# A change to a kernel

A Trainium2 kernel in raw Bass. Each change is traced through the code before it is run; then its result is given, and at the end why.

## The inputs

From the reference program:

~~~python
kernel_name = 'mk_seq_preln_d2_jaxref_r4_1acac3'
~~~

The reference program's inputs, by name, type and shape:

~~~text
L0_attn_x: float32 [4, 2048, 256]
L0_attn_ln1_w: float32 [256]
L0_attn_mu_r: float32 [256]
L0_attn_mu_k: float32 [256]
L0_attn_mu_v: float32 [256]
L0_attn_mu_w: float32 [256]
L0_attn_mu_g: float32 [256]
L0_attn_Wr: float32 [256, 256]
L0_attn_Wk: float32 [256, 256]
L0_attn_Wv: float32 [256, 256]
L0_attn_Wg: float32 [256, 256]
L0_attn_Wo: float32 [256, 256]
L0_attn_w0: float32 [256]
L0_attn_wA: float32 [256, 64]
L0_attn_wB: float32 [64, 256]
L0_attn_u: float32 [16, 16]
L0_attn_gn_w: float32 [16, 16]
L0_attn_gn_b: float32 [16, 16]
L0_attn_ln2_w: float32 [256]
L0_attn_ffn_w1: float32 [256, 1024]
L0_attn_ffn_w2: float32 [1024, 256]
L0_ffn_shared_up: float32 [2, 128, 256]
L0_ffn_shared_down: float32 [2, 256, 128]
L0_ffn_routed_up: float32 [16, 128, 256]
L0_ffn_routed_down: float32 [16, 256, 128]
L0_ffn_router_w: float32 [16, 256]
L1_attn_W_in: float32 [1024, 256]
L1_attn_W_conv: float32 [512, 1, 4]
L1_attn_b_conv: float32 [512]
L1_attn_W_x: float32 [32, 512]
L1_attn_W_dt: float32 [512, 512]
L1_attn_b_dt: float32 [512]
L1_attn_W_out: float32 [256, 512]
L1_attn_A_log: float32 [512, 16]
L1_attn_D: float32 [512]
L1_ffn_router_w0: float32 [256, 32]
L1_ffn_wg0: float32 [32, 256, 128]
L1_ffn_wu0: float32 [32, 256, 128]
L1_ffn_wd0: float32 [32, 128, 256]
L1_ffn_router_w1: float32 [256, 32]
L1_ffn_wg1: float32 [32, 256, 128]
L1_ffn_wu1: float32 [32, 256, 128]
L1_ffn_wd1: float32 [32, 128, 256]
~~~

## The kernel

This version passes the check below. Parts that the changes do not touch are left out, as marked.

~~~python
from contextlib import ExitStack
import concourse.bass as bass
from concourse import mybir
P = 128
ALU = mybir.AluOpType
ACT = mybir.ActivationFunctionType
F32 = mybir.dt.float32
EPS_LN = 1e-5
EPS_RMS = 1e-6
EPS_GN = 1e-5
LANE_STEP = 8192
A_COLS = ("mu_r", "mu_k", "mu_v", "mu_w", "mu_g", "ln1_w", "ln2_w", "w0", "u")
# ... lines 13 to 16 left out
class Lane:
    def __init__(self, nc, engine, name, stack):
        self.engine = engine
        self.sem = stack.enter_context(nc.semaphore(name))
        self.pause = stack.enter_context(nc.semaphore(name + "_pause"))
# ... lines 22 to 24 left out
    def mark(self, instruction):
        self.count += 1
        instruction.then_inc(self.sem, 1)
        self.last = Mark(self, self.count, self.body)
        return self.last
    def after(self, *marks):
        for m in marks:
            if m is None or m.body != self.body or self.waited.get(m.lane, 0) >= m.ordinal:
                continue
            self.waited[m.lane] = m.ordinal
            self.engine.wait_ge(m.lane.sem, m.lane.base + m.ordinal)
    def after_alone(self, *marks):
        self.after(*marks)
        self.engine.sem_inc(self.pause, 1)
# ... lines 39 to 43 left out
class Lanes:
# ... lines 45 to 52 left out
    def begin(self, index):
# ... lines 54 to 60 left out
        self.sp.engine.sem_inc(self.sp.pause, 1)
# ... lines 62 to 72 left out
        self.freed = [None] * count
    def begin(self):
        self.turn, self.freed = 0, [None] * self.count
# ... lines 76 to 80 left out
        self.freed[i] = "held"
# ... lines 82 to 112 left out
        for _, _, stages in self.streams:
# ... lines 114 to 116 left out
        while any(stages for _, _, stages in self.streams) and not until():
# ... lines 118 to 133 left out
def matmuls(nc, out, pairs):
    for n, (lhsT, rhs) in enumerate(pairs):
# ... lines 136 to 138 left out
def layer0_phase(nc, psum, consts, I, L, sems, x_in, x_out, second_layer):
    C, D, H, DK, LORA, F = 512, 256, 16, 16, 64, 1024
    E, SH, TOP = 16, 2, 4
    KB, TL, HP, FB = D // P, C // P, P // DK, F // P
    NCH = x_in.shape[0] * x_in.shape[1] // C
    HALF = C // 2
    with ExitStack() as st, ExitStack() as scanning:
        sb = lambda name, shape, dt=F32: st.enter_context(nc.sbuf_tensor("a_" + name, shape, dt))
        brief = lambda name, shape, dt=F32: scanning.enter_context(nc.sbuf_tensor("a_" + name, shape, dt, side="right"))
        sem = lambda name: sems.enter_context(nc.semaphore("a_" + name))
        pe, act, dve, pool, sp = L.pe, L.act, L.dve, L.pool, L.sp
        s_load, s_xa, s_vout, s_gout = sem("load"), sem("xa"), sem("vout"), sem("gout")
        s_xb, s_store = ([sem(f"{n}{i}") for i in range(2)] for n in ("xb", "store"))
# ... lines 152 to 156 left out
        W_router, iota = sb("W_router", [P, KB, E]), sb("iota", [P, 32])
# ... lines 158 to 161 left out
        cols = {n: col_pack[:, i, :] for i, n in enumerate(names)}
        ident, neghalf = consts["ident"], consts["neghalf"]
# ... lines 164 to 168 left out
        kv, S, prod = brief("kv", [P, NV, C + 1]), brief("S", [P, NS, C + 1]), brief("prod", [P, NP, C])
        v_rows = nc.dram_tensor("v_rows", (2, D, C), F32).ap()
# ... lines 171 to 182 left out
        lora = sb("lora", [LORA, C])
        gates, gT = sb("gates", [P, TL, E]), lora[0:E, :]
        g_rows = nc.dram_tensor("g_rows", (2, E, C), F32).ap()
        g_rep, s_grep = sb("g_rep", [P, NG, C]), [sem(f"grep{i}") for i in range(NG)]
        small = lambda n: [sb(f"{n}{i}", [P, TL]) for i in range(3)]
        stats, mv = ([sb(f"{n}{i}", [P, TL, w]) for i in range(3)] for n, w in (("stats", 6), ("mv", 2)))
        rstd, shift, ms = small("rstd"), small("shift"), small("ms")
        ln_rstd, ln_shift = small("ln_rstd"), small("ln_shift")
        ssq, eps_gn, eps_rms = sb("ssq", [P, TL]), sb("eps_gn", [P, 1]), sb("eps_rms", [P, 1])
        R = router_buffers(nc, st, "a", 1, E, TOP)
        pairs = [(W[n][:, :, :], I["a_" + n]) for n in ("Wr", "Wk", "Wv", "Wg")]
        pairs += [(wA[:, :, :], I["a_wA"]), (wB[:, :], I["L0_attn_wB"]), (chunk_mask[:, :], I["chunk_mask"]),
                  (ident[:, :], I["ident"]), (col_pack[:, :, :], I["a_cols"]), (same_head[:, :], I["same_head"]), (of_head[:, :], I["of_head"]),
                  (to_value[:, :, :], I["to_value"])]
        later = [(W["Wo"][:, :, :], I["a_Wo"]), (w1[:, :, :], I["a_w1"]), (w2[:, :, :], I["a_w2"]),
                 (W_up[:, :, :, :], I["b_up"]), (W_down[:, :, :], I["b_down"]), (W_router[:, :, :], I["b_router"]), (iota[:, :], I["iota"])]
        loaded = load(nc, s_load, pairs + later)
        nc.vector.memset(neghalf[:, :], -0.5)
        nc.vector.memset(eps_gn[:, :], EPS_GN)
        nc.vector.memset(eps_rms[:, :], EPS_RMS)
        assert EPS_GN == EPS_LN
# ... lines 204 to 216 left out
        OB, EB, FD, G = 0, Banks(psum, 2, 2), Banks(psum, 4, 1), Banks(psum, 5, 3)
        flat = lambda ap: ap.rearrange("p a b -> p (a b)")
        m_done, in_small, now = {}, [], [0]
        def is_done(*names):
            return all(n in m_done for n in names)
        def rest(steps):
            until = now[0] + steps
            for _ in range(3 * steps):
# ... lines 225 to 227 left out
        def normalise(src, i, m_src):
# ... lines 229 to 231 left out
            dve.after_alone(m)
            for t in range(TL):
                m = dve.mark(nc.vector.bn_aggr(mv[i][:, t, :], stats[i][:, t, :]))
            if i:
                yield from rest(1)
                return log_root(rstd[i], mv[i][:, :, 1], eps_gn, m)
            dve.after(m)
            m = dve.mark(nc.vector.tensor_scalar(rstd[i][:, :], mv[i][:, :, 1], EPS_LN, None, ALU.add))
            yield from rest(2)
            return inverse_root(rstd[i], m)
        def log_root(v, square, eps, m):
            act.after(m)
            m = act.mark(nc.scalar.activation(v[:, :], square, ACT.Ln, bias=eps[:, 0:1]))
            act.after(m)
            return act.mark(nc.scalar.activation(v[:, :], v[:, :], ACT.Exp, scale=-0.5))
        def inverse_root(v, m):
            pool.after(m)
            return pool.mark(nc.gpsimd.tensor_tensor(v[:, :], v[:, :], neghalf[:, 0:TL], ALU.pow))
        def shifted(i, scale, m):
            dve.after(m)
            return dve.mark(nc.vector.scalar_tensor_tensor(out=shift[i][:, :], in0=mv[i][:, :, 0], scalar=-1.0, in1=scale, op0=ALU.mult, op1=ALU.mult))
        def scaled(dst, src, scale, bias):
            for t in range(TL):
                if bias is None:
                    m = act.mark(nc.scalar.activation(dst[:, t, :], src[:, t, :], ACT.Copy, scale=scale[:, t:t + 1]))
                else:
                    m = act.mark(nc.scalar.activation(dst[:, t, :], src[:, t, :], ACT.Identity, scale=scale[:, t:t + 1], bias=bias[:, t:t + 1]))
            return m
        def transposed(src, dst, m_src, scale=None):
# ... lines 261 to 280 left out
        def load_xb(c):
# ... lines 282 to 284 left out
            nc.sync.dma_start(xb[slot][:, :, :], chunk_of(chunks_in, c)).then_inc(s_xb[slot], 16)
        def before(c):
# ... lines 287 to 341 left out
            scanned = m_done.get(("scanned", c - 2), [])
# ... lines 343 to 456 left out
        def attention_out(c):
# ... lines 458 to 464 left out
            products = []
# ... lines 466 to 477 left out
            act.engine.wait_ge(s_xb[slot], 16 * (c // 2) + 16)
# ... lines 479 to 482 left out
            for half, (i, bank, m) in enumerate(products):
                dve.after(m, m_x1)
                part = flat(x1[:, 2 * half:2 * half + 2, :])
# ... lines 486 to 509 left out
        def feed_forward(c):
# ... lines 511 to 513 left out
            for half in range(2):
# ... lines 515 to 543 left out
                part = flat(xb[slot][:, 2 * half:2 * half + 2, :])
                FD.freed[j] = m_done["mid", c, half] = dve.mark(nc.vector.tensor_tensor(part, part, sums, ALU.add))
        def expert_inputs(c):
# ... lines 547 to 569 left out
            prob, others = R["prob"], R["chosen"]
            dve.after(m)
            m = dve.mark(nc.vector.tensor_reduce(R["peak"][:, :], bank[:, 0:TL * E].rearrange("p (t e) -> p t e", e=E), mybir.AxisListType.X, ALU.max, negate=True))
# ... lines 573 to 592 left out
            m = dve.mark(nc.vector.tensor_tensor(gates[:, :, :], gates[:, :, :], R["total"][:, :].unsqueeze(2).broadcast_to([P, TL, E]), ALU.mult))
# ... lines 594 to 621 left out
        def experts(c):
# ... lines 623 to 627 left out
            NE = SH + E
# ... lines 629 to 665 left out
            for half, (i, bank) in enumerate(banks):
                part = flat(xb_[:, 2 * half:2 * half + 2, :])
# ... lines 668 to 685 left out
        def scans(chunks):
            m_kv, m_scan, m_prod, m_sum, m_kept, m_start = ({} for _ in range(6))
            total = len(chunks) * steps
# ... lines 689 to 691 left out
            def fetch_channel(g, s, c):
# ... lines 693 to 695 left out
                rows = v_rows[c % 2, at:at + HP, :]
                nc.sync.dma_start(kv[:, g % NV, 1:C + 1], rows.unsqueeze(1).broadcast_to([HP, DK, C])).then_inc(s_vrep[g % NV], 16)
            for g in range(total + 7):
# ... lines 699 to 757 left out
                if g < total:
# ... lines 759 to 763 left out
                    while main and Columns.sent < target:
                        sent = Columns.sent
                        for _ in range(3):
# ... lines 767 to 773 left out
        def stages(c):
            def prepare():
                main, chain, inputs, ahead = [], [], [], []
                if c >= 1:
                    main.append(block_work(c - 2 if c >= 2 else None, c - 1))
                    chain.append(attention_out(c - 1))
                    inputs.append(expert_inputs(c - 1))
                if c + 1 < NCH:
                    ahead.append(before(c + 1))
# ... lines 783 to 790 left out
        left.streams[0][2].extend([block_work(last - 1, last), experts(last)])
        left.streams[1][2].append(attention_out(last))
        left.streams[2][2].append(expert_inputs(last))
# ... lines 794 to 796 left out
        def wait_stored(engine, chunks=None):
            for slot in range(2):
                engine.wait_ge(s_store[slot], 16 * (NCH // 2 if chunks is None else len(range(slot, chunks, 2))))
        left.streams[3][2].append(second_layer(wait_stored, [m_done["o free bank", last, kb] for kb in range(KB)]))
        left.drain()
    return EB.freed[0]
def layer1_phase(nc, psum, consts, I, L, sems, Z, route_of, x_in, x_out):
    C, D, E, N, KC = 512, 256, 512, 16, 4
    KB, EB, TL, NCH = D // P, E // P, C // P, x_in.shape[0] // C
    PER_SEQ = 4
    NE, GR, TOP, EX = Z.ne, Z.GROUPS, Z.TOP, Z.EXPERTS
    AX = mybir.AxisListType.X
    with ExitStack() as st, ExitStack() as early:
        sb = lambda name, shape, dt=F32: st.enter_context(nc.sbuf_tensor("c_" + name, shape, dt))
        soon = lambda name, shape, dt=F32: early.enter_context(nc.sbuf_tensor("c_" + name, shape, dt, side="right"))
        sem = lambda name: sems.enter_context(nc.semaphore("c_" + name))
        pe, act, dve, pool, sp = L.pe, L.act, L.dve, L.pool, L.sp
        s_load, s_rest, s_xa, s_xb, s_store, s_bout = (sem(n) for n in ("load", "rest", "xa", "xb", "store", "bout"))
        ident, neghalf = consts["ident"], consts["neghalf"]
        norm = [None, None]
        small = lambda place, i: {n: place(f"{n}{i}", [P, TL, *w]) for n, w in (("stats", [6]), ("mv", [2]), ("rstd", []), ("shift", []))}
        wait_stored, bank_marks = yield
        dead = L.so_far()
        W_in, W_dt = soon("W_in", [P, KB, 2 * E]), soon("W_dt", [P, EB, E])
        W_B = soon("W_B", [P, EB, N])
        col_pack = soon("cols", [P, EB, N + KC + 3])
        A = col_pack[:, :, 0:N]
        conv_w = col_pack[:, :, N:N + KC]
        b_conv, b_dt, skip = (col_pack[:, :, N + KC + i:N + KC + i + 1] for i in range(3))
        taps, skip_diag = soon("taps", [P, EB, KC, P]), soon("skip_diag", [P, EB, P])
        xs, dt, dtx = ([soon(f"{n}0", [P, EB, C])] for n in ("xs", "dt", "dtx"))
        gate = [soon("gate0", [P, TL, E])]
        xa, xT = soon("xa", [P, TL, D]), soon("xT", [P, KB, C])
# ... lines 830 to 835 stand in the diff
        s_sorted = [sem(f"sorted{i}") for i in range(2)]
        NR, NX, DA, ND = 8, 6, 3, 3
        chunks = lambda ap: ap.rearrange("(c t p) d -> p c t d", p=P, t=TL)
        chunks_in, chunks_out = chunks(x_in), chunks(x_out)
        chunk_of = lambda view, c: view[:, c, :, :]
        flat = lambda ap: ap.rearrange("p a b -> p (a b)")
        G, YB = Banks(psum, 0, 3), 6
        G.freed = [*bank_marks, "held"]
        per_chunk = 16 * TL * Z.picks
        m_done = {}
        def is_done(*names):
            return all(n in m_done for n in names)
        LAG, POOL_LAG = 2, 5
        def pause(n):
            for _ in range(n):
                yield
        def normalise(src, dst, buf, m_src, m_free):
            stats, mv, rstd, shift = (buf[n] for n in ("stats", "mv", "rstd", "shift"))
            dve.after(*m_src)
            for t in range(TL):
                m = dve.mark(nc.vector.bn_stats(stats[:, t, :], src[:, t, :]))
# ... lines 857 to 868 stand in the diff
            act.after(m, *m_free)
            for t in range(TL):
                m = act.mark(nc.scalar.activation(dst[:, t, 0:D], src[:, t, :], ACT.Identity, scale=rstd[:, t:t + 1], bias=shift[:, t:t + 1]))
                if t % 2:
                    yield
            return m
        def transposed(src, dst, blocks, m_src, m_free):
            marks, held = [], []
            for kb in range(blocks + LAG):
                if kb >= LAG:
                    i, bank, m = held[kb - LAG]
                    act.after(m, *m_free)
                    m = G.freed[i] = act.mark(nc.scalar.copy(dst[:, kb - LAG, :], bank))
                    marks.append(m)
                if kb < blocks:
                    i, bank = yield from G.claim(pe)
                    pe.after(m_src)
                    for t in range(TL):
                        m = nc.tensor.transpose(bank[:, t * P:(t + 1) * P], src[:, t, kb * P:(kb + 1) * P], ident[:, :])
                    held.append((i, bank, pe.mark(m)))
# ... lines 889 to 893 left out
        def load_xb(c):
            if c >= 1:
                sp.engine.wait_ge(s_store, c * 16)
                sp.after(m_done["xb free", c - 1])
            nc.sync.dma_start(xb[:, :, :], chunk_of(chunks_in, c)).then_inc(s_xb, 16)
        def opening():
            sp.after(*dead)
# ... lines 901 to 908 stand in the diff
            dve.after(m)
            dve.mark(nc.vector.tensor_scalar(A, A, -1.0, None, ALU.mult))
            for e in range(EB):
                for j in range(KC):
                    dve.mark(nc.vector.tensor_scalar(taps[:, e, j, :], ident[:, :], conv_w[:, e, j:j + 1], None, ALU.mult))
                m = dve.mark(nc.vector.tensor_scalar(skip_diag[:, e, :], ident[:, :], skip[:, e, :], None, ALU.mult))
# ... lines 915 to 918 left out
        def before(c):
            slot = c % 2
            xs_, dt_, dtx_, gate_ = xs[slot], dt[slot], dtx[slot], gate[slot]
# ... lines 922 to 933 left out
            else:
                act.after(m_conv, m_done["pre", c - 1])
                m_halo = act.mark(nc.scalar.copy(pre[:, :, 0:KC - 1], pre[:, :, C:C + KC - 1]))
            scanned = m_done.get(("scanned", c - 2), [])
            while c >= 2 and not scanned:
                yield
                scanned = m_done.get(("scanned", c - 2), [])
            m_xs, m_gate = {}, {}
            def inner(e0):
                pair, held = (e0, e0 + 1), []
                for e in pair:
# ... lines 945 to 947 left out
                    held.append((e, i, bank, m))
# ... lines 949 to 951 left out
                for e, i, bank, m in held:
                    act.after(m, m_halo)
                    m_in[e] = m_done["pre", c] = G.freed[i] = act.mark(nc.scalar.copy(pre[:, e, KC - 1:KC - 1 + C], bank))
                    yield
                held = []
                for e in pair:
# ... lines 958 to 964 left out
                    held.append((e, i, bank, m))
                    yield
                yield
                for e, i, bank, m in held:
                    act.after(m, *scanned)
                    m_xs[e] = G.freed[i] = act.mark(nc.scalar.activation(xs_[:, e, :], bank, ACT.Silu, bias=b_conv[:, e, :]))
# ... lines 971 to 976 left out
            def gates(t0):
                held = []
                for t in (t0, t0 + 1):
# ... lines 980 to 982 left out
                    held.append((t, i, bank, m))
                    yield
                yield
                for t, i, bank, m in held:
                    act.after(m, *y_marks)
                    m_gate[t] = G.freed[i] = act.mark(nc.scalar.activation(gate_[:, t, :], bank, ACT.Silu))
# ... lines 989 to 993 left out
            yield from pause(LAG)
            act.after(m, m_done.get(("tmp free", 1)))
            m = G.freed[i] = act.mark(nc.scalar.copy(B, bank[0:N, :]))
# ... lines 997 to 1001 left out
            def step_size(e):
                i, bank = yield from G.claim(pe)
                for k in range(EB):
                    m = nc.tensor.matmul(bank, W_dt[:, k, e * P:(e + 1) * P], xs_[:, k, :], start=(k == 0), stop=(k == EB - 1))
                    if k == 1:
                        yield
                m = pe.mark(m)
                yield from pause(LAG)
# ... lines 1010 to 1017 stand in the diff
                act.after(m)
# ... lines 1019 to 1026 stand in the diff
            yield
            nc.scalar.preload_act_table_set("natural_log_exp_and_others")
            yield from staggered([step_size(e) for e in range(EB)], 4)
        def staggered(stages, gap):
            running, k = [], 0
            while stages or running:
                if stages and k % gap == 0:
                    running.append(stages.pop(0))
# ... lines 1035 to 1039 left out
        def after_scan(c):
# ... lines 1041 to 1044 left out
            if c == 0:
                for lane in (pe, dve):
                    lane.engine.wait_ge(s_rest, rest_loaded)
            while not is_done(("gated", c, EB - 1)):
                yield
            m = m_done["gated", c, EB - 1]
# ... lines 1051 to 1057 stand in the diff
                for t in range(2):
                    at = (2 * half + t) * P
# ... lines 1060 to 1067 stand in the diff
            yield
            sp.after(m_x)
            nc.sync.dma_start(chunk_of(chunks_out, c), xb[:, :, :]).then_inc(s_store, 16)
            while c >= 2 and not is_done(("sorted", c - 2)):
                yield
            xn_ = route.xn[c % 2]
# ... lines 1074 to 1077 left out
            marks = yield from transposed(xn_, yT, KB, m_xn, [])
            m_done["xn free", c] = marks[-1]
            yield
            pe.after(*marks)
            m = yield from router(nc, L, G, yT, W_router, R, iota, GR, EX, TOP, LAG)
            chosen = R["chosen"][:, :, :].rearrange("p (t g) e -> p t (g e)", t=TL)
# ... lines 1084 to 1090 stand in the diff
            for t in range(TL):
                dve.after(m)
                m = dve.mark(nc.vector.tensor_tensor(ahead[:, t + 1, :], ahead[:, t, :], chosen[:, t, :], ALU.add))
            m_done["ahead"] = m
            yield
            i, bank = yield from G.claim(pe)
            pe.after(m)
            ranks = bank[:, 0:TL * NE]
            if c == NCH - 1:
                j, counts = yield from G.claim(pe)
                m_all = pe.mark(matmuls(nc, counts[:, 0:NE], [(ones[:, :], ahead[:, TL, :])]))
            m_rank = m_done["yT free", c] = pe.mark(matmuls(nc, ranks, [(tri[:, :], R["chosen"][:, :, :].rearrange("p r e -> p (r e)")),
                                                                       (ones[:, :], ahead[:, 0:TL, :].rearrange("p t e -> p (t e)"))]))
            yield from pause(LAG)
            dve.after(m_rank)
            if c == NCH - 1:
                dve.after(m_all)
                m = G.freed[j] = dve.mark(nc.vector.tensor_scalar(over[:, :], counts[:, 0:NE], float(Z.room), None, ALU.is_gt))
                dve.after(m)
                for g in range(GR):
                    mine = slice(g * EX, (g + 1) * EX)
                    m = dve.mark(nc.vector.tensor_tensor_scan(route.to_annex[:, mine], ones[:, 0:EX], over[:, mine], 0.0, ALU.mult, ALU.add))
                dve.after(m)
                m = dve.mark(nc.vector.tensor_scalar(route.to_annex[:, :], route.to_annex[:, :], float(Z.annex), float(Z.annexes - Z.room - Z.annex), ALU.mult, ALU.add))
                dve.after(m)
                m = dve.mark(nc.vector.tensor_tensor(route.to_annex[:, :], route.to_annex[:, :], route.room[:, :], ALU.subtract))
                dve.after(m)
                m = dve.mark(nc.vector.tensor_tensor(route.to_annex[:, :], route.to_annex[:, :], over[:, :], ALU.mult))
                moved = R["prob"][:, :, :].rearrange("p (t g) e -> p t (g e)", t=TL)
# ... lines 1120 to 1123 left out
                m = dve.mark(nc.vector.tensor_tensor(moved, moved, route.to_annex[:, :].unsqueeze(1).broadcast_to([P, TL, NE]), ALU.mult))
                dve.after(m)
                m = dve.mark(nc.vector.tensor_tensor(moved, moved, in_bank, ALU.add))
                dve.after(m)
                ranks = moved.rearrange("p t e -> p (t e)")
            m = G.freed[i] = dve.mark(nc.vector.tensor_tensor(
                at_pick[:, :, :, :], R["onehot"][:, :, :, :],
                ranks.rearrange("p (r e) -> p r e", e=EX).unsqueeze(2).broadcast_to([P, TL * GR, TOP, EX]), ALU.mult))
            yield
            dve.after(m)
            m = dve.mark(nc.vector.tensor_reduce(flat(place[:, :, :, :].rearrange("p t g k -> p t (g k)")), at_pick[:, :, :, :].rearrange("p r s e -> p (r s) e"), AX, ALU.add))
            dve.after(m)
            m = dve.mark(nc.vector.scalar_tensor_tensor(out=place[:, :, :, :].rearrange("p t g k -> p (t g) k"), in0=R["index_f"][:, :, :], scalar=float(Z.pitch),
                                                        in1=place[:, :, :, :].rearrange("p t g k -> p (t g) k"), op0=ALU.mult, op1=ALU.add))
            yield
            dve.after(m)
            m_done["placed", c] = [dve.mark(nc.vector.tensor_copy(flat(route.to_row[:, c % 2, :, :]), flat(place[:, :, :, :].rearrange("p t g k -> p t (g k)")))), m_xn]
        def sort_rows(c):
            while not is_done(("placed", c)):
                yield
            yield from pause(POOL_LAG)
            pool.after_alone(*m_done["placed", c])
            for k in range(TOP):
                if k:
                    yield from pause(POOL_LAG)
                    pool.engine.wait_ge(s_sorted[c % 2], c // 2 * per_chunk + per_chunk // TOP)
                    pool.after_alone(pool.mark(nc.gpsimd.tensor_tensor(route.xn[c % 2][:, :, D], route.xn[c % 2][:, :, D], ones[:, 0:TL], ALU.add)))
                for t in range(TL):
                    for g in range(GR):
                        at = g * TOP + k
                        nc.gpsimd.indirect_dma_start(out=route.sorted_rows[g], in_=route.xn[c % 2][:, t, :], in_offset=None,
                                                     out_offset=bass.IndirectOffsetOnAxis(ap=route.to_row[:, c % 2, t, at:at + 1], axis=0),
                                                     bounds_check=Z.rows - 1).then_inc(s_sorted[c % 2], 16)
# ... lines 1157 to 1165 left out
        def scans():
            m_da, m_dbx, m_scan, m_sum, m_kept = ({} for _ in range(5))
            total = NCH * steps
# ... lines 1169 to 1172 left out
            for g in range(total + AHEAD + 4):
# ... lines 1174 to 1200 left out
                if 0 <= q < total:
# ... lines 1202 to 1209 left out
                    m_scan[q] = dve.mark(nc.vector.tensor_tensor_scan(hs[:, q % NR, :], psum[:, DA + q % ND, :], dbx[:, q % NX, :], first, ALU.mult, ALU.add))
                q = g - AHEAD - 1
                if 0 <= q < total:
                    cq, sq = divmod(q, steps)
                    e, n = divmod(sq, N)
                    if n % 4 == 3:
                        act.after(m_scan[q])
                        r = q % NR
                        m_kept[q] = act.mark(nc.scalar.copy(carry[:, e, n - 3:n + 1], hs[:, r - 3:r + 1, C - 1]))
# ... lines 1219 to 1224 left out
                    for t in range(TL):
                        last = nc.tensor.matmul(psum[:, YB + e % 2, t * P:(t + 1) * P], hs[:, q % NR, t * P:(t + 1) * P], ident[:, :],
                                                is_transpose=True, start=False, stop=(n == N - 1 and t == TL - 1), skip_group_check=True)
                    m_sum[q] = pe.mark(last)
                    if sq == steps - 1:
                        m_done["scanned", cq] = [m_dbx[q], m_da[q], m_sum[q]]
                q = g - AHEAD - 4
                if 0 <= q < total and q % N == N - 1:
# ... lines 1233 to 1238 left out
                if g < total:
                    background.pull()
            marks = L.so_far()
            after.append(after_scan(NCH - 1))
            sort.append(sort_rows(NCH - 1))
# ... lines 1244 to 1246 left out
        G.freed[2] = last_bank
# ... lines 1248 to 1251 left out
        route = route_of()
        tri, ones = route.tri, route.ones
        W_out, W_router, iota = sb("W_out", [P, EB, D]), sb("W_router", [P, KB, NE]), sb("iota", [P, 32])
# ... lines 1255 to 1257 left out
        at_pick = sb("at_pick", [P, TL * GR, TOP, EX])
        place, over = sb("place", [P, TL, GR, TOP]), sb("over", [P, NE])
        R = router_buffers(nc, st, "c", GR, EX, TOP)
        gate.append(sb("gate1", [P, TL, E]))
        for buffers, n in ((xs, "xs"), (dt, "dt"), (dtx, "dtx")):
            buffers.append(sb(n + "1", [P, EB, C]))
# ... lines 1264 to 1266 left out
        rest_loaded = load(nc, s_rest, [(W_out[:, :, :], I["c_W_out"]), (W_router[:, :, :], I["d_router"]), (iota[:, :], I["iota"]),
                                        (tri[:, :], I["tri"]), (token_row[:, :], I["token_row"]), (route.room[:, :], I["d_room"])])
        dve.mark(nc.vector.memset(route.ahead[:, TL, :], 0.0))
        dve.mark(nc.vector.memset(ones[:, :], 1.0))
        scanned_out = scans()
        route.ended = s_store, 16 * NCH
        route.sorted = s_sorted, NCH // 2 * per_chunk
        route.scanned = scanned_out
def router(nc, L, G, xT, W_router, R, iota, groups, experts, top, lag=1):
    TL, KB = 4, 2
# ... lines 1277 to 1327 stand in the diff
def router_buffers(nc, st, name, groups, experts, top):
    rows = 4 * groups
    shapes = {"peak": [P, rows], "total": [P, rows], "prob": [P, rows, experts], "best": [P, rows, 8], "index_f": [P, rows, top],
              "onehot": [P, rows, top, experts], "chosen": [P, rows, experts]}
    R = {n: st.enter_context(nc.sbuf_tensor(f"{name}_{n}", s, F32)) for n, s in shapes.items()}
    R["mv"] = st.enter_context(nc.sbuf_tensor(f"{name}_router_mv", [P, 4, 2], F32))
    R["rstd"] = st.enter_context(nc.sbuf_tensor(f"{name}_router_rstd", [P, 4], F32))
    R["index"] = st.enter_context(nc.sbuf_tensor(f"{name}_index", [P, rows, 8], mybir.dt.uint32))
    return R
class SortedExperts:
    GROUPS, EXPERTS, TOP, SLOTS = 2, 32, 2, 128
    def __init__(self, tokens):
        self.picks = self.GROUPS * self.TOP
        self.ne = self.GROUPS * self.EXPERTS
        self.tiles = tokens * self.TOP // self.SLOTS + self.EXPERTS
# ... lines 1343 to 1346 left out
        assert 3 * (self.room + 1) > tokens * self.TOP
        self.zeros = self.annexes + 2 * self.annex
        self.rows = self.zeros + self.SLOTS
        self.width = 256 + 1
        self.results = tokens * self.TOP
class Route:
    def __init__(self, nc, st, tokens, sorted_rows):
        Z = self.sizes = SortedExperts(tokens)
        self.sorted_rows = sorted_rows
        sb = lambda name, shape, dt=F32: st.enter_context(nc.sbuf_tensor("route_" + name, shape, dt))
        self.weights = sb("weights", [P, tokens // P, Z.picks])
        self.room, self.to_annex = sb("room", [P, Z.ne]), sb("to_annex", [P, Z.ne])
        self.xn = [sb(f"xn{i}", [P, 4, Z.width]) for i in range(2)]
        self.to_row = sb("to_row", [P, 2, 4, Z.picks], mybir.dt.int32)
        self.ahead = sb("ahead", [P, 5, Z.ne])
        self.tri, self.ones = sb("tri", [P, P]), sb("ones", [P, P])
def sorted_experts_phase(nc, psum, consts, I, L, sems, route, x_in, results, out):
    Z = route.sizes
    C, D = 512, 256
    KB, TL, TT = D // P, C // P, x_in.shape[0] // P
    PK, NE, E, TOP, GR, SL = Z.picks, Z.ne, Z.EXPERTS, Z.TOP, Z.GROUPS, Z.SLOTS
    NCH, NT = TT // TL, Z.tiles
    I32 = mybir.dt.int32
    WE = (KB + 1) * 2 * P
    weights, ones, before, ident = route.weights, route.ones, route.ahead[:, TL, :], consts["ident"]
    NX, NY, N3, NID, AHEAD = 8, 6, 4, 16, 6
    BLOCK = 4
    with ExitStack() as st:
        sb = lambda name, shape, dt=F32: st.enter_context(nc.sbuf_tensor("d_" + name, shape, dt))
        sem = lambda name: sems.enter_context(nc.semaphore("d_" + name))
# ... lines 1377 to 1380 left out
        s_pad = [sem(f"pad{i}") for i in range(NE // BLOCK)]
        LATE = 8
        PLACES = 2 * E - LATE
        w = st.enter_context(nc.sbuf_tensor("d_w", [P, PLACES * WE], F32, side="right"))
        UNIT = 2 * TOP * D
# ... lines 1386 to 1391 left out
        got = [w[:, at:at + UNIT].rearrange("p (t k d) -> p t k d", t=2, k=TOP) for at in got_at]
# ... lines 1393 to 1397 left out
        counts, free, whole = sb("counts", [NE, 1]), sb("free", [NE, 1]), sb("whole", [NE, 1], I32)
# ... lines 1399 to 1505 left out
        total = GR * NT
# ... lines 1507 to 1513 left out
        def pad(block):
# ... lines 1515 to 1517 left out
            for row in numbers(of_pad, block * BLOCK, nc.sync.engine, Z.rows - SL):
                nc.sync.dma_start(route.sorted_rows[g][bass.ds(row, SL), :], zeros[:, :]).then_inc(s_pad[block], 16)
# ... lines 1520 to 1569 left out
        for s in range(total + 5):
# ... lines 1571 to 1598 left out
            if 0 <= q < total:
# ... lines 1600 to 1620 left out
                m_to[q] = dve.mark(nc.vector.tensor_tensor(to_row[:, i:i + 1], row, is_zero[:, i:i + 1], ALU.add))
                dve.after(m_silu)
                m_h[q] = GU.freed[b] = dve.mark(nc.vector.tensor_tensor(h[:, q % N3, :], h[:, q % N3, :], bank[:, P:2 * P], ALU.mult))
            if s < total and s + AHEAD < total:
                fetch_rows(s + AHEAD)
            q = s - 3
            if 0 <= q < total:
# ... lines 1628 to 1634 left out
                m_y[q] = DN.freed[b] = dve.mark(nc.vector.tensor_copy(ys[:, q % NY, :], bank[:, 0:D]))
# ... lines 1636 to 1657 left out
        for i in range(NX):
            nc.sync.wait_ge(s_x[i], 16 * len(range(i, total, NX)))
        for i in range(NY):
            nc.sync.wait_ge(s_y[i], 16 * len(range(i, total, NY)))
        for i in range(E // BLOCK):
            nc.sync.wait_ge(s_w[i], 32 * GR)
        for i in range(NE // BLOCK):
            nc.sync.wait_ge(s_pad[i], padded(i))
        for i in range(NG1):
            nc.sync.wait_ge(s_got[i], 16 * (got_before(i) + len(range(i, units, NG1))))
        for i in range(NCH):
            nc.sync.wait_ge(s_acc[i], 16)
        nc.sync.wait_ge(s_out, 16 * NCH)
        nc.all_engine_barrier()
def build(nc, I, out):
    with ExitStack() as st:
        T, D = out.shape[0] * out.shape[1], out.shape[2]
        consts = {"ident": st.enter_context(nc.sbuf_tensor("ident", [P, P], F32)),
                  "neghalf": st.enter_context(nc.sbuf_tensor("neghalf", [P, 4], F32))}
        psum = st.enter_context(nc.psum_tensor("psum", [P, 8, 512], F32))
        x2, x3 = (nc.dram_tensor(n, (T, D), F32).ap() for n in ("x2", "x3"))
        sorted_rows = [nc.dram_tensor(f"sorted_rows{g}", (SortedExperts(T).rows, SortedExperts(T).width), F32).ap() for g in range(SortedExperts.GROUPS)]
        results = [nc.dram_tensor(f"results{g}", (SortedExperts(T).results + 16 * P, D), F32).ap() for g in range(SortedExperts.GROUPS)]
        L, sems = Lanes(nc, "all", st), st
        routes = []
        def route_of():
            routes.append(Route(nc, st, T, sorted_rows))
            return routes[0]
        second = layer1_phase(nc, psum, consts, I, L, sems, SortedExperts(T), route_of, x2, x3)
        next(second)
        last_bank = layer0_phase(nc, psum, consts, I, L, sems, I["L0_attn_x"], x2, lambda *given: second.send(given))
        for _ in iter(lambda: next_or_end(second, last_bank), True):
            pass
        sorted_experts_phase(nc, psum, consts, I, L, sems, routes[0], x3, results, out)
# ... lines 1692 to 1697 left out
def shape_constants():
# ... lines 1699 to 1703 left out
    Z = SortedExperts(tokens)
# ... lines 1705 to 1712 left out
    return {"same_head": (p[:, None] % 8 == p[None, :] % 8).astype(np.float32) / dk, "to_value": to_value,
# ... lines 1714 to 1716 left out
            "token_row": (Z.TOP * (p[:, None] + P * np.arange(4)[None, :])).astype(np.float32),
            "iota": np.tile(np.arange(32, dtype=np.float32), (P, 1)), "ident": np.eye(P, dtype=np.float32),
            "chunk_mask": mask.astype(np.float32)}
def value_order():
    import numpy as np
    p = np.arange(P)
    rows = (p % 8) * 16 + (p % 32) // 8 * 4 + p // 32
    return np.concatenate([rows, rows + P])
def by_rows(w):
    return w.reshape(-1, P, w.shape[-1]).transpose(1, 0, 2)
def layouts(i):
# ... lines 1728 to 1736 left out
    c = {n: i["L1_attn_" + n] for n in ("W_in", "W_dt", "W_out", "W_x", "W_conv", "A_log", "b_conv", "b_dt", "D")}
    d["c_W_in"], d["c_W_dt"], d["c_W_out"] = (by_rows(c[n].T) for n in ("W_in", "W_dt", "W_out"))
    d["c_W_B"] = by_rows(c["W_x"][c["W_x"].shape[0] // 2:].T)
    rows = np.concatenate([c["A_log"], c["W_conv"][:, 0, :]] + [c[n][:, None] for n in ("b_conv", "b_dt", "D")], axis=1)
    d["c_cols"] = by_rows(rows)
    experts = []
# ... lines 1743 to 1746 left out
    experts = np.concatenate(experts)
# ... lines 1748 to 1773 left out
~~~

## The check

Each version is built for the chip and then run in the instruction-level simulator with its race detector on. The run must end, and the outputs must be finite and agree with the reference within bounds. A version can fail by a data race, a semaphore race, a deadlock, NaN or inf, wrong values, a read of memory that it has not written, or a refusal by the build. The simulator fills memory that was never written with NaN and refuses most reads of bytes that still belong to an earlier tile.

## Change 1, to the kernel above

~~~diff
--- before.py
+++ after.py
@@ -830,6 +830,7 @@
         pre, tmp = soon("pre", [P, EB, C + KC - 1]), soon("tmp", [P, 2, C])
         B = tmp[0:N, 1, :]
         norm[0] = small(soon, 0)
+        eps = soon("eps", [P, 1])
         NB = 4
         b_rows = nc.dram_tensor("b_rows", (2, N, C), F32).ap()
         s_brep = [sem(f"brep{i}") for i in range(N // NB)]
@@ -857,12 +858,12 @@
             dve.after_alone(m)
             for t in range(TL):
                 m = dve.mark(nc.vector.bn_aggr(mv[:, t, :], stats[:, t, :]))
-            dve.after(m)
-            m = dve.mark(nc.vector.tensor_scalar(rstd[:, :], mv[:, :, 1], EPS_LN, None, ALU.add))
-            yield from pause(POOL_LAG)
-            pool.after(m)
-            m = pool.mark(nc.gpsimd.tensor_tensor(rstd[:, :], rstd[:, :], neghalf[:, 0:TL], ALU.pow))
-            yield
+            yield from pause(LAG)
+            act.after(m)
+            m = act.mark(nc.scalar.activation(rstd[:, :], mv[:, :, 1], ACT.Ln, bias=eps[:, 0:1]))
+            act.after(m)
+            m = act.mark(nc.scalar.activation(rstd[:, :], rstd[:, :], ACT.Exp, scale=-0.5))
+            yield from pause(LAG)
             dve.after(m)
             m = dve.mark(nc.vector.scalar_tensor_tensor(out=shift[:, :], in0=mv[:, :, 0], scalar=-1.0, in1=rstd[:, :], op0=ALU.mult, op1=ALU.mult))
             yield from pause(LAG)
@@ -901,8 +902,11 @@
             loaded = load(nc, s_load, [(W_in[:, :, :], I["c_W_in"]), (col_pack[:, :, :], I["c_cols"]), (W_B[:, :, :], I["c_W_B"]), (W_dt[:, :, :], I["c_W_dt"])])
             wait_stored(sp.engine, 2)
             load_xa(0)
+            dve.after(*dead)
+            m_eps = dve.mark(nc.vector.memset(eps[:, :], EPS_LN))
             yield from pause(12)
             act.engine.wait_ge(s_load, loaded)
+            act.after(m_eps)
             m = act.mark(nc.scalar.activation(A, A, ACT.Exp))
             yield
             dve.engine.wait_ge(s_load, loaded)
@@ -1010,8 +1014,8 @@
                 act.after(m, *scanned, m_done.get(("tmp free", e % 2)))
                 if e == 1:
                     act.engine.wait_ge(s_bout, c * 16 + 16)
-                m_z = act.mark(nc.scalar.activation(dt_[:, e, :], bank, ACT.Identity, bias=b_dt[:, e, :]))
-                m = G.freed[i] = act.mark(nc.scalar.activation(tmp[:, e % 2, :], bank, ACT.Abs, bias=b_dt[:, e, :]))
+                act.mark(nc.scalar.activation(tmp[:, e % 2, :], bank, ACT.Abs, bias=b_dt[:, e, :]))
+                m = m_z = act.mark(nc.scalar.activation(bank, bank, ACT.Identity, bias=b_dt[:, e, :]))
                 yield
                 act.after(m)
                 m = act.mark(nc.scalar.activation(tmp[:, e % 2, :], tmp[:, e % 2, :], ACT.Exp, scale=-1.0))
@@ -1019,8 +1023,9 @@
                 m = act.mark(nc.scalar.activation(tmp[:, e % 2, :], tmp[:, e % 2, :], ACT.Ln, bias=1.0))
                 yield from pause(LAG)
                 dve.after(m, m_z)
-                m = m_done["tmp free", e % 2] = m_done["dt", c, e] = dve.mark(nc.vector.scalar_tensor_tensor(
-                    out=dt_[:, e, :], in0=dt_[:, e, :], scalar=0.0, in1=tmp[:, e % 2, :], op0=ALU.max, op1=ALU.add))
+                dve.after(*scanned)
+                m = G.freed[i] = m_done["tmp free", e % 2] = m_done["dt", c, e] = dve.mark(nc.vector.scalar_tensor_tensor(
+                    out=dt_[:, e, :], in0=bank, scalar=0.0, in1=tmp[:, e % 2, :], op0=ALU.max, op1=ALU.add))
                 yield
                 dve.after(m, *scanned)
                 m_done["dtx", c, e] = dve.mark(nc.vector.tensor_tensor(dtx_[:, e, :], dt_[:, e, :], xs_[:, e, :], ALU.mult))
@@ -1051,7 +1056,7 @@
             y_free = [m_done.get(("yT free", c - 1))]
             marks = m_done["y", c] = yield from transposed(gate[slot], yT, EB, m, y_free)
             yield
-            dve.engine.wait_ge(s_xb, c * 16 + 16)
+            products = []
             for half in range(2):
                 i, bank = yield from G.claim(pe)
                 pe.after(*marks)
@@ -1060,8 +1065,11 @@
                     m = matmuls(nc, bank[:, t * D:(t + 1) * D], [(yT[:, e, at:at + P], W_out[:, e, :]) for e in range(EB)])
                     if t == 0:
                         yield
-                m = pe.mark(m)
-                yield from pause(LAG)
+                products.append((i, bank, pe.mark(m)))
+                yield
+            yield from pause(LAG)
+            dve.engine.wait_ge(s_xb, c * 16 + 16)
+            for half, (i, bank, m) in enumerate(products):
                 dve.after(m)
                 part = flat(xb[:, 2 * half:2 * half + 2, :])
                 m_x = G.freed[i] = dve.mark(nc.vector.tensor_tensor(part, part, bank, ALU.add))
@@ -1084,7 +1092,9 @@
             part = slice(c * TL, (c + 1) * TL)
             dve.after(m_xn)
             dve.mark(nc.vector.tensor_scalar(xn_[:, :, D], token_row[:, :], float(c * C * TOP), None, ALU.add))
-            dve.mark(nc.vector.tensor_scalar(route.weights[:, part, :].rearrange("p t (g k) -> p (t g) k", g=GR), R["best"][:, :, 0:TOP], 0.5, None, ALU.mult))
+            dve.after(m)
+            dve.mark(nc.vector.scalar_tensor_tensor(out=route.weights[:, part, :].rearrange("p t (g k) -> p (t g) k", g=GR), in0=R["best"][:, :, 0:TOP], scalar=0.5,
+                                                    in1=R["total"][:, :].unsqueeze(2).broadcast_to([P, TL * GR, TOP]), op0=ALU.mult, op1=ALU.mult))
             ahead = route.ahead
             dve.after(m, m_done.get("ahead"))
             m = dve.mark(nc.vector.tensor_copy(ahead[:, 0, :], ahead[:, TL, :]))
@@ -1277,51 +1287,45 @@
     NE = groups * experts
     pe, act, dve = L.pe, L.act, L.dve
     rows = TL * groups
+    prob, best = R["prob"], R["best"]
     i, bank = yield from G.claim(pe)
     for t in range(TL):
         m = matmuls(nc, bank[:, t * NE:(t + 1) * NE], [(xT[:, kb, t * P:(t + 1) * P], W_router[:, kb, :]) for kb in range(KB)])
     m = pe.mark(m)
-    for _ in range(lag - 1):
+    scores = bank[:, 0:TL * NE].rearrange("p (r e) -> p r e", e=experts)
+    picks = bank[:, TL * NE:TL * NE + rows * top].rearrange("p (r k) -> p r k", k=top)
+    for _ in range(lag + 1):
+        yield
+    dve.after(m)
+    m = dve.mark(nc.vector.tensor_reduce(R["peak"][:, :], scores, mybir.AxisListType.X, ALU.max))
+    dve.after(m)
+    m = dve.mark(nc.vector.tensor_tensor(prob[:, :, :], scores, R["peak"][:, :].unsqueeze(2).broadcast_to([P, rows, experts]), ALU.subtract))
+    for _ in range(lag):
         yield
     act.after(m)
-    m = act.mark(nc.scalar.copy(R["prob"][:, :, :].rearrange("p r e -> p (r e)"), bank[:, 0:TL * NE]))
-    G.freed[i] = m
+    m = act.mark(nc.scalar.activation(prob[:, :, :], prob[:, :, :], ACT.Exp))
     for _ in range(lag):
         yield
     dve.after(m)
-    m = dve.mark(nc.vector.tensor_reduce(R["peak"][:, :], R["prob"][:, :, :], mybir.AxisListType.X, ALU.max))
-    dve.after(m)
-    m = dve.mark(nc.vector.tensor_tensor(R["prob"][:, :, :], R["prob"][:, :, :], R["peak"][:, :].unsqueeze(2).broadcast_to([P, rows, experts]), ALU.subtract))
-    for _ in range(lag):
-        yield
-    act.after(m)
-    m = act.mark(nc.scalar.activation(R["prob"][:, :, :], R["prob"][:, :, :], ACT.Exp))
-    for _ in range(lag):
-        yield
-    dve.after(m)
-    m = dve.mark(nc.vector.tensor_reduce(R["total"][:, :], R["prob"][:, :, :], mybir.AxisListType.X, ALU.add))
-    dve.after(m)
-    m = dve.mark(nc.vector.reciprocal(R["total"][:, :], R["total"][:, :]))
-    dve.after(m)
-    m = dve.mark(nc.vector.tensor_tensor(R["prob"][:, :, :], R["prob"][:, :, :], R["total"][:, :].unsqueeze(2).broadcast_to([P, rows, experts]), ALU.mult))
+    m_total = dve.mark(nc.vector.tensor_reduce(R["total"][:, :], prob[:, :, :], mybir.AxisListType.X, ALU.add))
+    for r in range(rows):
+        m = dve.mark(nc.vector.max(best[:, r, :], prob[:, r, :]))
+        if r == rows // 2 - 1:
+            yield
     yield
     dve.after_alone(m)
     for r in range(rows):
-        m = dve.mark(nc.vector.max(R["best"][:, r, :], R["prob"][:, r, :]))
+        m = dve.mark(nc.vector.max_index(R["index"][:, r, :], best[:, r, :], prob[:, r, :]))
         if r == rows // 2 - 1:
             yield
     yield
-    dve.after_alone(m)
-    for r in range(rows):
-        m = dve.mark(nc.vector.max_index(R["index"][:, r, :], R["best"][:, r, :], R["prob"][:, r, :]))
-        if r == rows // 2 - 1:
-            yield
-    yield
+    dve.after(m, m_total)
+    m = dve.mark(nc.vector.tensor_copy(picks, R["index"][:, :, 0:top]))
+    dve.mark(nc.vector.tensor_copy(R["index_f"][:, :, :], R["index"][:, :, 0:top]))
+    dve.mark(nc.vector.reciprocal(R["total"][:, :], R["total"][:, :]))
     dve.after(m)
-    m = dve.mark(nc.vector.tensor_copy(R["index_f"][:, :, :], R["index"][:, :, 0:top]))
-    dve.after(m)
-    m = dve.mark(nc.vector.tensor_tensor(R["onehot"][:, :, :, :], iota[:, 0:experts].unsqueeze(1).unsqueeze(1).broadcast_to([P, rows, top, experts]),
-                                         R["index_f"][:, :, :].unsqueeze(3).broadcast_to([P, rows, top, experts]), ALU.is_equal))
+    m = G.freed[i] = dve.mark(nc.vector.tensor_tensor(R["onehot"][:, :, :, :], iota[:, 0:experts].unsqueeze(1).unsqueeze(1).broadcast_to([P, rows, top, experts]),
+                                                      picks.unsqueeze(3).broadcast_to([P, rows, top, experts]), ALU.is_equal))
     dve.after(m)
     yield
     return dve.mark(nc.vector.tensor_reduce(R["chosen"][:, :, :], R["onehot"][:, :, :, :].rearrange("p r s e -> p r e s"), mybir.AxisListType.X, ALU.add))
~~~

### Trace

1. Hunks in order.
 - (a) `eps = soon("eps", [P, 1])`: new 4-byte column in SBUF, right side.
 - (b) layer 1 `normalise`: the DVE add and Pool pow become ACT Ln with `eps` and ACT Exp; touches `mv`, `rstd`.
 - (c) `opening`: a DVE memset of `eps`, and an ACT wait on it.
 - (d) `step_size`: Abs goes first, Identity is written back into the PSUM bank, and DVE reads the bank; `G.freed[i]` moves to DVE.
 - (e) `after_scan`: both output products are issued before either is added; the `s_xb` wait moves down.
 - (f) routing weights: scaled by `R["total"]`.
 - (g) `router`: works from the PSUM bank, leaves `prob` unnormalised, and writes `picks` into the same bank.

2. Space for `eps`. The new tensor is one float per partition, beside buffers such as `W_in` at 2·512·4 = 4096 bytes. Growth is negligible. `early` holds it, as it holds `norm[0]`, and neither is reallocated in the printed lines.

3. Who writes `eps` before its first read? `dve.after(*dead)` comes before the memset, so bytes reused from layer 0's scan buffers are ordered behind every lane's marks up to that point. The marks in `dead` belong to instructions already issued, so this wait cannot depend on a later DVE instruction. In `normalise`, ACT waits on the last `bn_aggr` mark. The DVE semaphore counts one per mark, so if the memset was issued earlier its increment is included. The memset follows `load_xa(0)` without a yield, and `normalise` for chunk 0 needs that load. The code that orders `opening` against `before(0)` is left out, but `act.after(m_eps)` also precedes ACT's first work on A.

4. Layer 1 `normalise`, removed waits: DVE on its own `bn_aggr`, and Pool on the add. The new chain is `act.after(m)` → Ln, `act.after(m)` → Exp, and then the kept `dve.after(m)` before the `shift` operation. Every read after write has a wait. For reuse of a buffer: ACT's Ln overwrites `rstd`, read by an earlier DVE `shift`; that DVE operation has a lower ordinal than the `bn_aggr` waited for. DVE overwrites `shift`, read by earlier ACT Identity operations; those have lower ACT ordinals than the Exp that DVE waits for. `mv` is overwritten by a later `bn_aggr` after DVE has already waited for the Exp behind the Ln that read it. Numerically, exp(-0.5·ln(var + 1e-5)) is the inverse root. The Trainium skill's page on ScalarE activation LUTs gives Exp a loose but small error, 165 ULP measured, and names a set holding both functions.

5. `step_size`, e = 0, then 1. `act.after(m, *scanned, tmp free)` precedes both ACT operations, and e = 1 still waits for `s_bout` before overwriting `tmp[:, 1, :]`, where `B` lives. Abs reads the bank, then Identity writes it in place. Could the write overtake the read? Both are consecutive on ACT with no wait between them, and Identity likely goes through the same elements behind Abs. Neither operation reads what the other writes, so no stale read arises.

6. Does Exp see a finished `tmp`? `m` is now Identity's mark, one above Abs's mark on the same counter, so the wait covers both. Ln follows through `act.after(m)`. DVE waits for `m` and `m_z`, so ACT has left the bank before DVE reads it, and the bank is released at the DVE mark. PE therefore cannot collide with that read. The operation has one PSUM input and one SBUF input, which the one-PSUM-input limit of VectorE permits.

7. `dt_` is now first written by DVE, not ACT. For c = 0 and 1, `scanned` is empty and each slot is fresh. For c = 2, slot 0 is reused, and `dve.after(*scanned)` holds `m_dbx`, `m_da` and `m_sum` of chunk 0's last step. That closes the overwrite. The value max(z, 0) + ln(1 + exp(-|z|)) is unchanged.

8. Can longer bank holding stop the generators? G has three banks. Each `step_size` holds one and claims no second, so two of them drain by themselves. In `after_scan`, half 0 holds one bank while half 1 claims another, and both are then added and freed. The `transposed` calls in that same stream already hold one while claiming one. `router` holds its bank to the one-hot operation and claims nothing meanwhile. With one such after-stream and one pair from `inner` or `gates`, two holders leave a third bank for either to finish. The lines that run `inner` and `gates`, and `claim` itself, are left out, so a three-way hold is not shown.

9. Product adds: each loop trip does `dve.after(m)` with its own stored mark, and `s_xb` is waited for at c·16 + 16 before either touches `xb`. Bank columns are 2·256 = 512 floats, exactly one bank. `m_x` ends as half 1's mark, so the store wait includes half 0.

10. `router` sizes: NE = 64, so scores fill columns 0–255; rows = 8 and top = 2 put `picks` in 256–271, within 512. DVE waits for PE before the peak and for the peak before the subtraction, ACT waits for the subtraction, and DVE waits for Exp before the sum and the maxima. `prob` is not normalised, but scaling a row by a positive number does not change its order.

11. Index part: `dve.after_alone(m)` covers the last max, and `dve.after(m, m_total)` covers the last `max_index` and the sum. The uint32 to float copy writes 4-byte words to PSUM, which is allowed. The second `dve.after(m)` names the `picks` copy, while `index_f` and the reciprocal have later ordinals. Is either read too early? The one-hot reads only `iota` in SBUF and `picks` in PSUM, so no. The bank is freed at this operation, its last reader.

12. Weights: `dve.after(m)` waits for the returned `chosen` mark, later than the reciprocal and the maxima. The operation gives best·0.5·(1/total), the former product in another order. `total` is [P, 8] broadcast to [P, 8, 2], with rows ordered (t g) on both sides. `index_f` in `placed` is read behind many waits. On the last chunk `moved` reuses `prob` only after `max_index`.

13. No traced step reaches a fault. The riskiest new access is the in-place Identity on a PSUM bank with DVE reading it afterwards; `dve.after(m, m_z)` and the later `G.freed[i]` close it. What remains open is bank-claim pacing in unprinted lines. The forecast is that the version passes.

Verdict before the run: it passes the check (chance of passing: 86 in 100).

### Result

The version failed with a data race.

~~~text
RaceCondition: Single-core race (core 0)
WRITE(d_w) without proper synchronization with prior op READ(c_eps) which is Activation instruction #3365, but this WRITE is only synchronized with Activation instructions through #3364. The current op is SDMA packets on HWDGE queue of SP (qSPDynamicHW) engines 0,1,2,3,4,5,6,7,8,9,10,11,12,13,14,15 (#1018 on engine 0).
Prior Instruction I-34049 : ACT Activation wait:S[all_dve]>=4409 out=[dt.float32@c_rstd1_set:[[4, 128], [1, 4]]] in=[dt.float32@c_mv1_set+1:[[8, 128], [2, 4]], dt.float32@c_eps_set:[[1, 128], [1, 1]], 1, 0] func=ActivationFunctionType.Ln  update:S[all_act]++1
Current Instruction I-34284 :  SP DMACopy out=[dt.float32@d_w_set+21504:[[43008, 128], [768, 2], [1, 768]]] in=[dt.float32@in_d_experts_set+2555904:[[768, 128], [98304, 2], [1, 768]]] queue=qSPDynamicHW mode=Copy oob_is_err=True cce_op=AluOpType.bypass single_packet=False ant_dge_precooked=True  update:S[d_w6]+=16
~~~

## Trying a fix

The message sets the SP load into `d_w`, which waits for Activation only through #3364, against #3365, the Ln that reads `c_eps` and writes `c_rstd1`. `eps = soon("eps", [P, 1])` put the constant on the right side behind 80704 bytes of `early` buffers. The load's elements 21504 to 23040 of 43008 lie 86016 to 79872 bytes below the top of `d_w`, so they cover it. `scans` takes `marks = L.so_far()` before it appends `after_scan(NCH - 1)`, whose normalisation, likely on a left-side `norm[1]`, still reads `eps`. The marks release `early` too soon for that read. The repair must keep the column alive through the last Ln. Later marks would delay every expert load. Layer 0 already holds the same 1e-5 in `eps_gn`; moving that column to `consts` serves both layers and makes the second memset unnecessary.

~~~diff
--- before.py
+++ after.py
@@ -189,5 +189,5 @@
         rstd, shift, ms = small("rstd"), small("shift"), small("ms")
         ln_rstd, ln_shift = small("ln_rstd"), small("ln_shift")
-        ssq, eps_gn, eps_rms = sb("ssq", [P, TL]), sb("eps_gn", [P, 1]), sb("eps_rms", [P, 1])
+        ssq, eps_gn, eps_rms = sb("ssq", [P, TL]), consts["eps"], sb("eps_rms", [P, 1])
         R = router_buffers(nc, st, "a", 1, E, TOP)
         pairs = [(W[n][:, :, :], I["a_" + n]) for n in ("Wr", "Wk", "Wv", "Wg")]
@@ -831,5 +831,5 @@
         B = tmp[0:N, 1, :]
         norm[0] = small(soon, 0)
-        eps = soon("eps", [P, 1])
+        eps = consts["eps"]
         NB = 4
         b_rows = nc.dram_tensor("b_rows", (2, N, C), F32).ap()
@@ -903,9 +903,6 @@
             wait_stored(sp.engine, 2)
             load_xa(0)
-            dve.after(*dead)
-            m_eps = dve.mark(nc.vector.memset(eps[:, :], EPS_LN))
             yield from pause(12)
             act.engine.wait_ge(s_load, loaded)
-            act.after(m_eps)
             m = act.mark(nc.scalar.activation(A, A, ACT.Exp))
             yield
@@ -1678,5 +1675,6 @@
         T, D = out.shape[0] * out.shape[1], out.shape[2]
         consts = {"ident": st.enter_context(nc.sbuf_tensor("ident", [P, P], F32)),
-                  "neghalf": st.enter_context(nc.sbuf_tensor("neghalf", [P, 4], F32))}
+                  "neghalf": st.enter_context(nc.sbuf_tensor("neghalf", [P, 4], F32)),
+                  "eps": st.enter_context(nc.sbuf_tensor("eps", [P, 1], F32))}
         psum = st.enter_context(nc.psum_tensor("psum", [P, 8, 512], F32))
         x2, x3 = (nc.dram_tensor(n, (T, D), F32).ap() for n in ("x2", "x3"))
~~~

The column in `consts` outlives all three phases, so no `d_w` load can own its bytes. Layer 0 fills it before its own ACT Ln reads it, and layer 1 reads it later on the same lane. Layer 0's space is unchanged; layer 1 moves 4 bytes from right to left and the expert phase gains 4, before any padding. The risks are an exact space limit in unprinted lines and a second fault hidden behind this race. Chance of passing: 83 in 100.

The patched version passed the check.

The run confirms that a column in `consts` closes the race; the patched version was not run on a chip. It cures the fault and keeps the change, giving up 4 bytes held through every phase and layer 1's own memset and wait. "Later marks would delay every expert load" is not shown: the printed lines do not say which loads wait for `marks`. That, and `norm[1]` on the left side, are guesses at left-out lines. Some of the lines that carry `marks` to this load's wait are left out too; the message shows only that its wait on Activation ends one instruction before the Ln.

## Why change 1 failed

The deciding rule is that bytes may pass to a new owner only after their last reader, so the new owner's first write must be ordered, directly or through other waits, behind that reader. The race message reports that this load breaks it. Before the change the tail used the immediate `EPS_LN` and `neghalf`, which lives in `consts`. The Trainium skill's architecture page says that engines run in parallel and synchronize only through semaphores, so on a chip weights could land in `eps` before the Ln reads it and spoil `rstd`; that outcome is not run.

The trace in hindsight. Step 2 went wrong. It said "`early` holds it, as it holds `norm[0]`, and neither is reallocated in the printed lines". The printed line `w = st.enter_context(nc.sbuf_tensor("d_w", [P, PLACES * WE], F32, side="right"))` allocates on that same side in the next phase.

The step also let `eps` live only as long as `norm[0]`. But `norm = [None, None]` has a second entry, and `norm[0] = small(soon, 0)` fills only the first. Its size for `W_in` was wrong too: `[P, KB, 2 * E]` with `E` = 512 is 2·1024·4 = 8192 bytes per partition, not 4096, though the failure does not rest on it.

Step 3 checked the first read of `eps` against earlier owners of the bytes and never its last read against later ones. Step 4 followed `normalise` without asking which calls come after the scan, though the order of `marks = L.so_far()` and `after.append(after_scan(NCH - 1))` was printed.

Step 5 has a false sentence on which the failure does not rest: "Neither operation reads what the other writes". Abs reads the bank that Identity then overwrites; what holds is that Identity does not read what Abs writes, and that the overwrite follows Abs in program order, with no wait between them.

Step 13 therefore named the wrong riskiest access: the in-place Identity it chose stands unchanged in the patched version.

To carry over. When a change gives a shared helper a new constant in a short-lived allocation, find the constant's last read, in the helper's last call, and check that the first write by the next owner of those bytes is ordered after it.
